# A change to a kernel

A Trainium2 kernel in raw Bass. Each change is traced through the code before it is run; then its result is given, and at the end why.

## The inputs

From the reference program:

~~~python
kernel_name = 'mk_conv_preact_d4_conv_nchw64_r2_4673d9'
~~~

The reference program's inputs, by name, type and shape:

~~~text
x: float32 [8, 32, 128, 128]
L0_conv_conv_w: float32 [32, 32, 3, 3]
L0_conv_conv_b: float32 [32]
L0_conv_bn_gamma: float32 [32]
L0_conv_bn_beta: float32 [32]
L0_conv_filt_x: float32 [1, 1, 3, 3]
L0_conv_filt_y: float32 [1, 1, 3, 3]
L1_conv_weight: float32 [32, 32, 3, 3]
L1_conv_bias: float32 [32]
L1_conv_op_w: float32 [81, 9]
L1_conv_op_b: float32 [81]
L2_conv_gate_w: float32 [1]
L2_conv_gate_b: float32 [1]
L3_conv_w1r: float32 [32, 32, 16, 16]
L3_conv_w1i: float32 [32, 32, 16, 16]
L3_conv_w2r: float32 [32, 32, 16, 16]
L3_conv_w2i: float32 [32, 32, 16, 16]
L3_conv_conv_w: float32 [32, 32, 3, 3]
L3_conv_conv_b: float32 [32]
~~~

## The kernel

This version passes the check below. Parts that the changes do not touch are left out, as marked.

~~~python
from contextlib import ExitStack
import concourse.bass as bass
from concourse import mybir
F32 = mybir.dt.float32
BF16 = mybir.dt.bfloat16
ALU = mybir.AluOpType
ACT = mybir.ActivationFunctionType
AX = mybir.AxisListType
B, C, H, W = 8, 32, 128, 128
P = 128
G = P // C
RB = H // G
PW = W + 2
CR = 4
CHUNKS = RB // CR
NPX = CR * W
TAPS = 9
STACKS = 3
COMBOS = 21
MODES = 16
KX = 2 * MODES
BIAS_ROWS = 3
PAIRS = [(0, 0), (1, 0), (2, 0), (0, 1), (1, 1), (0, 2)]
KROWS = BIAS_ROWS + TAPS * len(PAIRS)
GN_EPS = BN_EPS = 1e-5
MAG_EPS = 1e-6
START = 4
PR, PC = 3, 4
PIX = PR * PC
LANES = (PR + 2) * (PC + 2)
PHASES = PC + 2
NU = W // PC
HP = H + 1
ROWS = B * HP + 2
XROW = PHASES * NU * C
NROW = PHASES * NU
STEPS = TAPS * PIX
NV = 4
BLOCKS = -(-B * HP // (PR * 4 * NV))
FILL = 8
FILLS = -(-STEPS // FILL)
UG = 4
HALF_U = NU // 2
MAINS = 2 * NU // UG
FILL_AFTER = {0: (0,), 2: (1, 2), 3: (3,), 4: (4,), 5: (5,), 6: (6,), 7: (7,), 8: (8,), 10: (9, 10), 11: (11,), 12: (12,), 13: (13,)}
PIECES_D = (3, 7, 11, 15)
T2 = 2 * C
MIX_BANK = 4
QUAD = 4
QC = C // 4
XROWS = RB + 2
XSPAN = XROWS * PW
HALVES = 2
YPW = W + 4
CONST = {}
# ... lines 56 to 60 left out
NCONST = _at
def tap_pair(s, q):
    if s < 18:
        return (4 * (s // 9) + q, s % 9)
    k = 4 * (s - 18) + q
    return (8, k) if k < TAPS else None
def columns_of(m):
    return min(NV, (B * HP // PR - 4 * NV * m) // 4)
def first_row(m, q):
    return PR * (4 * NV * m + columns_of(m) * q)
def pieces(m):
    return [i for i in range(MAINS) if columns_of(m) == NV or i // 4 % 2 == 0]
def mains(m, i):
    return MAINS * m + len([n for n in pieces(m) if n < i])
def copies(m, i):
    by_d = len(PIECES_D) * m + len([n for n in pieces(m) if n < i and n in PIECES_D])
    return mains(m, i) - by_d, by_d
def piece_before(m, i, n):
    at = mains(m, i) - n
    m = min(at // MAINS, BLOCKS - 1)
    return m, pieces(m)[at - MAINS * m]
def fill_bank(f):
    return MIX_BANK + 2 * ((f + 1) % 2)
def fill_steps(f):
    return min(FILL, STEPS - FILL * f) // 2
class Ticks:
    def __init__(self, eng, sem):
        self.eng, self.sem, self.n = eng, sem, 0
    def inc(self, ins):
        ins.then_inc(self.sem, 1)
        self.n += 1
        return ins
    def wait(self):
        self.eng.wait_ge(self.sem, self.n)
def after(eng, sem, n):
    if n > 0:
        eng.wait_ge(sem, n)
def four_layers(nc, x, conv0_w, conv0_b, bn_gamma, bn_beta, filt_x, filt_y, conv1_w, mix1_w, conv1_b, op_rows,
                gate_w, gate_b, w1r, w1i, w2r, w2i, conv3_w, conv3_b, consts, out):
    def dram(name, shape, dt=F32):
        return nc.dram_tensor(name, shape, dt, kind="Internal")
# ... lines 102 to 111 left out
    def image_rows(t, b, n):
        return bass.AP(tensor=t, offset=(b * HP + 1) * n, ap=[[n, H], [1, n]])
    def separators(t, n):
        return bass.AP(tensor=t, offset=0, ap=[[HP * n, B + 1], [1, n]])
    def last_row(t, n):
        return bass.AP(tensor=t, offset=(ROWS - 1) * n, ap=[[n, 1], [1, n]])
    def image(t, b):
        return t[b].rearrange("c h w -> h c w")
    def layer1_image(b):
        return l1_dram.ap()[b * HP:b * HP + H]
    with ExitStack() as ctx:
        def sb(name, shape, dt=F32):
            return ctx.enter_context(nc.sbuf_tensor(name, shape, dt))
        def once(name):
            return ctx.enter_context(nc.semaphore(name))
        counted = []
        def sem(name):
            counted.append(once(name))
            return counted[-1]
        def two(name, make=once):
            return [make(name + "0"), make(name + "1")]
        arena = sb("arena", [P, 48300])
# ... lines 134 to 166 left out
        ps = ctx.enter_context(nc.psum_tensor("ps", [P, 8, NPX], F32))
        def part(at, n, rows=P):
            return arena[0:rows, at:at + n]
        def planes(at, width=W):
            return part(at, C * width).rearrange("p (c w) -> p c w", c=C)
        raw = [part(12288, 4096), part(16384, 4096)]
# ... lines 173 to 179 left out
        def phases(at):
            return part(at, XROW).rearrange("p (f u c) -> p f u c", f=PHASES, u=NU)
        xt = [planes(0), planes(22656)]
        yt = [planes(4096), planes(8192)]
        yp = [planes(12288, YPW), planes(26752, YPW)]
        xn1 = [phases(16512), phases(30976)]
        sqr = part(37120, 2048).rearrange("p (q u c) -> p q u c", q=2, u=NU)
        sq = part(39168, 2 * NPX).rearrange("p (a n) -> p a n", a=2)
        circ = part(40192, 8 * P).rearrange("p (a n) -> p a n", a=8)
        w_op = part(0, STEPS * T2).rearrange("p (s l) -> p s l", l=T2)
        ops = [part(at, STEPS * NV * NU) for at in (6912, 20736)]
        ysb = part(34560, 4 * HALF_U * STEPS).rearrange("p (t h u s) -> p t h u s", t=2, h=2, u=HALF_U)
        delta = part(41472, STEPS)
        norms = part(41580, 2 * 2 * NV * NU).rearrange("p (a t n) -> p a t n", a=2, t=2)
        w_mix = part(42092, TAPS * T2).rearrange("p (k o) -> p k o", o=T2)
        xs = part(42668, NV * HALF_U * T2).rearrange("p (e j u c) -> p e j u c", e=2, j=2, c=T2)
        stag = part(46764, NV * PR * W).rearrange("p (n a w) -> p n a w", n=NV, a=PR)
        xd = [planes(8192), planes(0), planes(4096)]
        ld = [planes(16384), planes(28996)]
        ld_first = planes(12288)
        xn3 = [planes(12288), planes(20480)]
        cpad = [part(24576 + XSPAN * n, XSPAN).rearrange("p (r w) -> p r w", w=PW) for n in range(2)]
        lo3 = part(33416, 2 * G * NPX).rearrange("p (a g n) -> p a g n", a=2, g=G)
        z = part(37512, C * 2 * KX).rearrange("p (c r x) -> p c r x", c=C, r=2)
        cs = part(39560, 2 * 2 * 4 * MODES * B).rearrange("p (r t x y b) -> p r t x y b", r=2, t=2, x=4, y=MODES)
        crossed = part(41608, 2 * NPX).rearrange("p (a n) -> p a n", a=2)
        wm = part(8192, 4 * C * 64).rearrange("p (t k m) -> p t k m", t=2, k=2 * C)
        ys = part(37512, 2048).rearrange("p (a b m) -> p a b m", a=8, b=B)
        v2 = part(8192, C * B * 2 * MODES, KX).rearrange("p (o b m) -> p o b m", o=C, b=B)
        v2b = part(31044, C * 2 * MODES, KX).rearrange("p (o m) -> p o m", o=C)
        u = part(28996, 2048).rearrange("p (m n) -> p m n", m=C // 2)
        xe = [planes(0), planes(20480), planes(24576)]
        le = [planes(4096), planes(16384), planes(32068)]
        def const(name, rows=P):
            a, b = CONST[name]
            return k[0:rows, a:b]
        dogm = const("dog").rearrange("p (a n) -> p a n", a=5)
        sobm = const("sobel").rearrange("p (a n) -> p a n", a=5)
        dftw = const("dft_w").rearrange("p (r n) -> p r n", r=2)
        idftw = const("idft_w")
        class Norm:
            def __init__(self, name, slot=0):
                self.slot = slot
                self.stats, self.mean, self.dev, self.var, self.shifted, self.root, self.out = (
                    once(f"{name}_{s}") for s in ("stats", "mean", "dev", "var", "shifted", "root", "out"))
                self.ready = once(f"{name}_ready") if name != "gn0" else None
        gn0, gn1, gn2, gn3 = Norm("gn0"), Norm("gn1"), Norm("gn2"), Norm("gn3", 2)
        const_loaded, shift_loaded, par_loaded, zero_ready, init_done, w0_loaded = (once(n) for n in (
            "const_loaded", "shift_loaded", "par_loaded", "zero_ready", "init_done", "w0_loaded"))
        zero_made, zero_stored, op_taken, op_placed, op_loaded, mix_loaded, delta_ready, ends_zero = (once(n) for n in (
            "zero_made", "zero_stored", "op_taken", "op_placed", "op_loaded", "mix_loaded", "delta_ready", "ends_zero"))
        step = once("step")
        conv0_mm, conv0_evac, conv0_stat = (once(n) for n in ("conv0_mm", "conv0_evac", "conv0_stat"))
        x_loaded, y_stored = two("x_loaded"), two("y_stored")
# ... lines 234 to 243 left out
        xd_loaded, x3_stored = ([once(f"{n}{i}") for i in range(3)] for n in ("xd_loaded", "x3_stored"))
        ld_loaded, l3_stored = two("ld_loaded"), two("l3_stored")
        x2_done, gray_mm, gray_done, dog_mm, dog_copy, sob_mm, sob_sq, mag_sum, mag_root, att_tanh, gain_done, att_mul, x3_done = (once(n) for n in (
            "x2_done", "gray_mm", "gray_done", "dog_mm", "dog_copy", "sob_mm", "sob_sq", "mag_sum", "mag_root", "att_tanh", "gain_done", "att_mul", "x3_done"))
        bands_ready, halo_ready, dfth_mm, dfth_copy, dftw_mm, dftw_copy, conv3_mm, conv3_evac = (once(n) for n in (
            "bands_ready", "halo_ready", "dfth_mm", "dfth_copy", "dftw_mm", "dftw_copy", "conv3_mm", "conv3_evac"))
        wm_loaded, spec_mm, spec_cross, spec_copy, spec_stored, spec_loaded = (once(n) for n in (
            "wm_loaded", "spec_mm", "spec_cross", "spec_copy", "spec_stored", "spec_loaded"))
        xe_loaded, le_loaded, out_stored = ([sem(f"{n}{i}") for i in range(3)] for n in ("xe_loaded", "le_loaded", "out_stored"))
        slice_done, idfth_mm, idfth_copy, idftw_mm, out_mul, out_done = (sem(n) for n in (
            "slice_done", "idfth_mm", "idfth_copy", "idftw_mm", "out_mul", "out_done"))
        def settle(eng):
            eng.nop(nofuse=True)
        block = ctx.enter_context(nc.Block())
        PARS = 8
        ZEROS = 5
        PLACED = TAPS * PR * 4
        def op_quads(m):
            n = columns_of(m) * NU
            return ops[m % 2][:, 0:STEPS * n].rearrange("p (g x s) -> p g x s", x=n, s=QUAD)
        def own_quads(m, f):
            return op_quads(m)[:, 2 * f:2 * f + -(-fill_steps(f) // 2), :, :]
        @block.sync
        def _(sp):
            def rows_in(tile, src, loaded):
                for h0 in (0, H // 2):
                    sp.dma_start(tile[h0:h0 + H // 2, :, :], src[h0:h0 + H // 2]).then_inc(loaded, 16)
            def x_in(b):
                own = x[b].rearrange("c (g r) w -> g c (r w)", g=G)
                rows = x[b].rearrange("c (g r) w -> g c r w", g=G)
                for g in range(G):
                    sp.dma_start(raw[b % 2][C * g:C * g + C, :], own[g]).then_inc(x_loaded[b % 2], 16)
                for g in range(1, G):
                    sp.dma_start(halo[C * g:C * g + C, b % 2, 0, :], rows[g - 1, :, RB - 1, :]).then_inc(x_loaded[b % 2], 16)
                    sp.dma_start(halo[C * g - C:C * g, b % 2, 1, :], rows[g, :, 0, :]).then_inc(x_loaded[b % 2], 16)
            def zeros_out():
                sp.wait_ge(zero_made, 1)
                sp.dma_start(separators(xcl, XROW), zero[0:B + 1, :]).then_inc(zero_stored, 16)
                sp.dma_start(last_row(xcl, XROW), zero[0:1, :]).then_inc(zero_stored, 16)
                sp.dma_start(separators(nimg, NROW), zero[0:B + 1, 0:NROW]).then_inc(zero_stored, 16)
                sp.dma_start(last_row(nimg, NROW), zero[0:1, 0:NROW]).then_inc(zero_stored, 16)
                sp.dma_start(w_dram.ap(), zero[:, 0:STEPS * C]).then_inc(zero_stored, 16)
            def operator_in():
                for j in range(TAPS):
                    cols = slice(18 * P, 18 * P + TAPS * C) if j == 8 else slice(TAPS * P * (j // 4), TAPS * P * (j // 4 + 1))
                    rows = op_rows[BIAS_ROWS - 1:BIAS_ROWS + TAPS, cols]
                    if j == 8:
                        own = rows.rearrange("r (k c) -> r k c", c=C)[:, :, 0:PC]
                    else:
                        own = rows.rearrange("r (k q c) -> r k q c", q=4, c=C)[:, :, j % 4, 0:PC]
                    sp.dma_start(op_dram.ap()[j], own).then_inc(op_taken, 16)
            def place_tap(j):
                dy, dx = divmod(j, 3)
                for a in range(PR):
                    col = PC * a * C + (PC + 2) * (a + dy) + dx
                    for my in range(3):
                        lane = (PC + 2) * (a + my)
                        dst = bass.AP(tensor=w_dram, offset=lane * STEPS * C + col, ap=[[PIX * C, 3 * TAPS], [STEPS * C + C + 1, PC]])
                        src = op_dram.ap()[j, 1 + 3 * my:4 + 3 * my].rearrange("r k b -> (r k) b")
                        sp.dma_start(dst, src, allow_slow_non_contiguous=True).then_inc(op_placed, 16)
                    dst = bass.AP(tensor=w_dram, offset=LANES * STEPS * C + col, ap=[[PIX * C, TAPS], [C + 1, PC]])
                    sp.dma_start(dst, op_dram.ap()[j, 0], allow_slow_non_contiguous=True).then_inc(op_placed, 16)
# ... lines 306 to 338 left out
            def norms_in(m):
                n = columns_of(m)
                for g in range(4):
                    for t in range(2):
                        rows = bass.AP(tensor=nimg, offset=first_row(m, 2 * t + g % 2) * NROW, ap=[[NU, LANES], [PR * NROW, n], [1, NU]])
                        dst = norms[C * g:C * g + LANES, m % 2, t, 0:n * NU].rearrange("p (n u) -> p n u", u=NU)
                        sp.dma_start(dst, rows).then_inc(norms_loaded[m % 2], 16)
            def pixels_in(m, half, e):
                for q in range(4):
                    for j in range(2):
                        src = bass.AP(tensor=xcl, offset=(first_row(m, q) + PR * (2 * e + j)) * XROW + HALF_U * C * half,
                                      ap=[[NU * C, LANES], [C, HALF_U], [1, C]])
                        dst = xs[C * q:C * q + LANES, e, j, :, C * (q % 2):C * (q % 2) + C]
                        sp.dma_start(dst, src).then_inc(xs_loaded[e], 16)
            def layer1_out(m):
                n = columns_of(m)
                for q in range(4):
                    dst = bass.AP(tensor=l1_dram, offset=first_row(m, q) * C * W, ap=[[W, C], [C * W, PR * n], [1, W]])
                    sp.dma_start(dst, stag[C * q:C * q + C, 0:n, :, :].rearrange("p n a w -> p (n a) w")).then_inc(l1_stored, 16)
# ... lines 358 to 396 left out
            def x1_in(t):
                sp.dma_start(xd[t % 3], x1_dram[t]).then_inc(xd_loaded[t % 3], 16)
            def l1_in(t):
                rows_in(ld_first if t == 0 else ld[t == 1], layer1_image(t), ld_loaded[t % 2])
# ... lines 401 to 423 left out
            sp.wait_ge(l1_stored, 64 * BLOCKS)
            def bands_out(t, half):
                bands = l3_dram[t].rearrange("c (g e j r) w -> e j c g (r w)", g=G, e=HALVES, j=4)
                sp.wait_ge(conv3_evac, 2 * t + half + 1)
                for j in range(4):
                    sp.dma_start(bands[half, j], lo3[C * j:C * j + C, half, :, :]).then_inc(l3_stored[half], 16)
            sp.wait_ge(x2_done, 4)
            l1_in(2)
            def weights_in():
                sp.wait_ge(x3_stored[(B - 2) % 3], 16 * ((B - 2) // 3 + 1))
                sp.wait_ge(bands_ready, B - 1)
                sp.wait_ge(dfth_mm, 4 * (B - 1))
                for r, t, w in ((0, 0, w1r), (1, 0, w1i), (0, 1, w2r), (1, 1, w2i)):
                    for q in range(4):
                        sp.dma_start(wm[C * q:C * q + C, t, C * r:C * r + C, :],
                                     w[:, :, 4 * q:4 * q + 4, :].rearrange("i o x y -> i o (x y)")).then_inc(wm_loaded, 16)
            def x3_in(b):
                sp.dma_start(xe[b % 3], x3_dram[b]).then_inc(xe_loaded[b % 3], 16)
            def l3_in(b):
                rows_in(le[b % 3], image(l3_dram, b), le_loaded[b % 3])
            for t in range(B):
                if t == B - 1:
# ... lines 446 to 448 left out
                if t >= 2:
                    bands_out(t - 2, 1)
                if t + 3 < B:
                    sp.wait_ge(x2_done, 4 * (t + 3))
# ... lines 453 to 457 left out
                if t >= 1:
                    bands_out(t - 1, 0)
            for half in range(2):
                sp.wait_ge(l3_stored[half], 64 * (B - 2))
            sp.wait_ge(x3_stored[(B - 3) % 3], 16 * ((B - 3) // 3 + 1))
            l3_in(0)
            l3_in(1)
            sp.wait_ge(gn3.out, 4 * B)
            sp.wait_ge(x3_stored[(B - 1) % 3], 16 * ((B - 1) // 3 + 1))
            x3_in(0)
            sp.wait_ge(bands_ready, B)
            sp.wait_ge(dfth_mm, 4 * B)
            x3_in(1)
            bands_out(B - 2, 1)
            sp.wait_ge(conv3_mm, 2 * (B - 1))
            x3_in(2)
            for t in range(2):
                sp.wait_ge(spec_copy, 2 * t + 2)
                for q in range(4):
                    first = MODES * t + 4 * q
                    sp.dma_start(spec_dram[first:first + 4].rearrange("x o m -> o x m"),
                                 ys[C * q:C * q + C, 4 * t:4 * t + 4, :, :].rearrange("p x b m -> p x (b m)")).then_inc(spec_stored, 16)
            sp.wait_ge(spec_stored, 16 * 8)
            sp.dma_start(arena[0:KX, 8192:8192 + C * B * 2 * MODES], spec_dram.rearrange("x o m -> x (o m)")).then_inc(spec_loaded, 16)
            for half in range(HALVES):
                bands_out(B - 1, half)
            for half in range(2):
                sp.wait_ge(l3_stored[half], 64 * B)
            l3_in(2)
            for b in range(B):
                sp.wait_ge(out_done, START + 8 * (b + 1))
                sp.dma_start(image(out, b), xe[b % 3]).then_inc(out_stored[b % 3], 16)
                if b + 3 < B:
                    l3_in(b + 3)
                if 1 <= b and b + 2 < B:
                    sp.wait_ge(out_stored[(b - 1) % 3], START + 16 * ((b - 1) // 3 + 1))
                    x3_in(b + 2)
            for b in range(B - 3, B):
                sp.wait_ge(out_stored[b % 3], START + 16 * (b // 3 + 1))
        @block.tensor
        def _(pe):
            def group_means(gn, n):
                pe.wait_ge(gn.stats, n + 1)
                after(pe, gn.shifted, n)
                for half, e in enumerate((1, 4)):
                    m = pe.matmul(ps[:, 4, 0:C], const("mean"), st[:, :, e], start=half == 0, stop=half == 1)
                m.then_inc(gn.mean, 1)
            def group_vars(gn, n):
                pe.wait_ge(gn.dev, n + 1)
                for half in range(2):
                    m = pe.matmul(ps[:, 4, 0:C], const("var"), dev[:, :, half], start=half == 0, stop=half == 1)
                m.then_inc(gn.var, 1)
            def conv(weights, tile, half, bank, taps=range(TAPS)):
                for tap in taps:
                    dy, dx = divmod(tap, 3)
                    for j in range(4):
                        r = 4 * CR * half + CR * j + dy
                        for g in range(G):
                            m = pe.matmul(ps[C * j:C * j + C, bank + g, :], weights[C * g:C * g + C, dy, dx, :],
                                          tile[C * g:C * g + C, r:r + CR, dx:dx + W], start=tap == 0, stop=tap == TAPS - 1)
                return m
# ... lines 519 to 521 left out
            def image_means(b):
                pe.wait_ge(gn0.stats, b + 1)
                after(pe, conv0_evac, 2 * (b - 1))
                pe.matmul(ps[:, 4, 0:1], const("same_o"), agg0[:, 0:1], start=True, stop=True).then_inc(gn0.mean, 1)
                pe.wait_ge(gn0.dev, b + 1)
                pe.matmul(ps[:, 5, 0:1], const("same_o"), col0[:, 2:3], start=True, stop=True).then_inc(gn0.var, 1)
            def conv0(b, half):
                pe.wait_ge(gn0.out, b + 1)
                after(pe, conv0_evac, 2 * b + half - 1)
                conv(w_conv0, xpad[b % 2], half, 4 * half).then_inc(conv0_mm, 1)
# ... lines 532 to 543 left out
            def filter5(h, n):
                pe.wait_ge(relu_done, 4 * h + n // 2 + 1)
                after(pe, c5_used, 8 * h + n - 1)
                for d in range(5):
                    m = pe.matmul(ps[:, n % 2, :], circ[:, d, :], yp[h % 2][:, 4 * n:4 * n + 4, 4 - d:4 - d + W], start=d == 0, stop=d == 4)
                m.then_inc(c5_mm, 1)
            def filter3(h, n):
                after(pe, c3_sq, 8 * h + n - 1)
                for d in range(3):
                    m = pe.matmul(ps[:, 2 + n % 2, :], circ[:, 5 + d, :], yp[h % 2][:, 4 * n:4 * n + 4, 4 - d:4 - d + W], start=d == 0, stop=d == 2)
                m.then_inc(c3_mm, 1)
# ... lines 555 to 631 left out
            def blur(t):
                pe.wait_ge(gray_done, t + 1)
                for d in range(5):
                    m = pe.matmul(ps[:, 5, W:2 * W], dogm[:, d, :], gray[:, d:d + W], start=d == 0, stop=d == 4)
                m.then_inc(dog_mm, 1)
            def sobel(t):
                pe.wait_ge(dog_copy, t + 1)
                for n, d in enumerate((0, 2)):
                    m = pe.matmul(ps[:, 5, 2 * W:3 * W], sobm[:, n, :], dog[:, d:d + W], start=n == 0, stop=n == 1)
                for d in range(3):
                    m = pe.matmul(ps[:, 5, 3 * W:4 * W], sobm[:, 2 + d, :], dog[:, d:d + W], start=d == 0, stop=d == 2)
                m.then_inc(sob_mm, 1)
            def dft_rows(t, n):
                pe.wait_ge(gn3.out, 4 * t + n + 1)
                after(pe, dfth_copy, 4 * t + n - 1)
                for c in range(QC * n, QC * n + QC):
                    at = 2 * KX * (c % QC)
                    m = pe.matmul(ps[:, 6 + n % 2, at:at + 2 * KX], xn3[t % 2][:, c, :], const("dft_h"), start=True, stop=True)
                m.then_inc(dfth_mm, 1)
            def dft_columns(t):
                pe.wait_ge(dfth_copy, 4 * (t + 1))
                after(pe, dftw_copy, 2 * t)
                for half in range(2):
                    for xx in range(4):
                        for q in range(4):
                            for r in range(2):
                                at = 256 + (4 * half + xx) * 2 * MODES
                                m = pe.matmul(ps[C * q:C * q + C, 4, at:at + 2 * MODES], z[:, :, r, MODES * half + 4 * q + xx],
                                              dftw[:, r, :], start=r == 0, stop=r == 1)
                m.then_inc(dftw_mm, 1)
            def gray_sum(t, n):
                pe.wait_ge(gn2.out, 4 * t + n + 1)
                if n == 0:
                    after(pe, sob_sq, t)
                for c in range(QC * n, QC * n + QC):
                    m = pe.matmul(ps[:, 5, 0:W], ident[:, :], xn3[t % 2][:, c, :], start=c == 0, stop=c == C - 1)
                if n == 3:
                    m.then_inc(gray_mm, 1)
            def conv3(t, half, taps):
                if taps[0] == 0:
                    if half == 0:
                        pe.wait_ge(halo_ready, t + 1)
                    after(pe, conv3_evac, 2 * t + half)
                m = conv(w_conv3, cpad[t % 2], half, 0, taps)
                if taps[-1] == TAPS - 1:
                    m.then_inc(conv3_mm, 1)
# ... lines 678 to 682 left out
            TAP_PARTS = ((0, 1, 2), (3, 4, 5), (6, 7, 8))
            for t in range(-2, B + 1):
                for n in range(4):
                    if t >= 2 and n < 2:
                        conv3(t - 2, 1, TAP_PARTS[n + 1])
                    if 0 <= t + 1 < B:
                        gray_sum(t + 1, n)
# ... lines 690 to 698 left out
                for n in range(4):
                    if 1 <= t < B and n < 3:
                        conv3(t - 1, 0, TAP_PARTS[n])
                    if 0 <= t < B:
                        dft_rows(t, n)
# ... lines 704 to 708 left out
                if 0 <= t < B:
                    if t + 2 < B:
                        pe.wait_ge(gn2.shifted, t + 3)
                    dft_columns(t)
                if 1 <= t < B:
                    conv3(t - 1, 1, TAP_PARTS[0])
            def mix_spectrum():
                for grp in range(4):
                    for m_ in range(KX):
                        x8, ky = 2 * grp + m_ // MODES, m_ % MODES
                        t, xx = divmod(x8, 4)
                        for q in range(4):
                            rows, at = slice(C * q, C * q + C), 2 * C * (q % 2)
                            m = pe.matmul(ps[at:at + 2 * C, 4 * (q // 2) + grp, 16 * m_:16 * m_ + 16], wm[rows, t, :, xx * MODES + ky],
                                          cs[rows, :, t, xx, ky, :], start=True, stop=True)
                    m.then_inc(spec_mm, 1)
            pe.wait_ge(wm_loaded, 16 * 16)
            pe.wait_ge(dftw_copy, 2 * B)
            pe.wait_ge(conv3_evac, 2 * (B - 1))
            mix_spectrum()
            pe.wait_ge(spec_copy, 4)
            for half in range(HALVES):
                conv3(B - 1, half, range(TAPS))
            pe.wait_ge(conv3_evac, 2 * B)
            with pe.Fori(0, B) as b:
                pe.wait_ge(slice_done, START + b + 1)
                for half in range(2):
                    if half == 0:
                        pe.wait_ge(idfth_copy, START + 2 * b)
                    settle(pe)
                    for j in range(8 * half, 8 * half + 8):
                        for q in range(4):
                            c, s = 2 * j + q // 2, q % 2
                            m = pe.matmul(ps[C * q:C * q + C, j // 4, H * (j % 4):H * (j % 4) + H], v2b[:, c, :],
                                          const("idft_h", KX)[:, H * s:H * s + H], start=True, stop=True)
                    m.then_inc(idfth_mm, 1)
                for half in range(2):
                    pe.wait_ge(idfth_copy, START + 2 * b + half + 1)
                    for q in range(4):
                        pe.wait_ge(out_mul, START + 8 * b + 4 * half + q - 3)
                        for c in range(16 * half + q, 16 * half + 16, 4):
                            rows, at = slice(2 * C * (c % 2), 2 * C * (c % 2) + 2 * C), W * (c % 16 // 4)
                            m = pe.matmul(ps[:, 4 + q, at:at + W], u[rows, c // 2, :], idftw[rows, :], start=True, stop=True)
                        m.then_inc(idftw_mm, 1)
        @block.scalar
        def _(act):
            for q in range(G):
                for dx in range(3):
                    act.dma_start(w_conv0[C * q:C * q + C, :, dx, :], conv0_w[C * dx:C * dx + C, :, :]).then_inc(w0_loaded, 16)
            act.wait_ge(const_loaded, 32)
            act.wait_ge(init_done, 1)
            def band_out(image, tile, half, stored):
                bands = image.rearrange("c (g e j r) w -> e j c g (r w)", g=G, e=HALVES, j=4)
                for j in range(4):
                    act.dma_start(bands[half, j], tile[C * j:C * j + C, half, :, :]).then_inc(stored[half], 16)
            for b in range(B):
                for half in range(HALVES):
                    act.wait_ge(conv0_mm, 2 * b + half + 1)
                    after(act, y_stored[half], 64 * b)
                    after(act, conv0_stat, 2 * b + half - 1)
                    for n in range(2):
                        m = nc.scalar.activation(ylo[:, half, 2 * n:2 * n + 2, :].rearrange("p g n -> p (g n)"),
                                                 ps[:, 4 * half + 2 * n:4 * half + 2 * n + 2, :].rearrange("p a n -> p (a n)"),
                                                 ACT.Identity, bias=bias[:, 0:1])
                    m.then_inc(conv0_evac, 1)
                    act.wait_ge(conv0_evac, 2 * b + half + 1)
                    band_out(y_dram[b], ylo, half, y_stored)
            def group_root(gn, n):
                act.wait_ge(gn.shifted, n + 1)
                nc.scalar.activation(root[:, :], sd[:, :], ACT.Sqrt).then_inc(gn.root, 1)
            def normalise(gn, n, q, tile, src):
                act.wait_ge(gn.ready, n + 1)
                for c in range(QC * q, QC * q + QC):
                    m = nc.scalar.activation(tile[:, c], src[:, c], ACT.Identity,
                                             scale=rstd[:, gn.slot + n % 2, c:c + 1], bias=nmr[:, gn.slot + n % 2, c:c + 1])
                m.then_inc(gn.out, 1)
            def relu(h, q):
                if q == 0:
                    act.wait_ge(yt_loaded[h % 2], 32 * (h // 2 + 1))
                    after(act, c3_mm, 8 * (h - 1))
                for c in range(QC * q, QC * q + QC):
                    m = nc.scalar.activation(yp[h % 2][:, c, 4:YPW], yt[h % 2][:, c, :], ACT.Relu, scale=bn_a[:, c:c + 1], bias=bn_b[:, c:c + 1])
                m.then_inc(relu_main, 1)
                act.wait_ge(relu_main, 4 * h + q + 1)
                tile = yp[h % 2][:, QC * q:QC * q + QC, :]
                nc.scalar.copy(tile[:, :, 0:4], tile[:, :, W:YPW]).then_inc(relu_done, 1)
            def gradient(h, n):
                act.wait_ge(c3_mm, 8 * h + n + 1)
                after(act, c3_used, 8 * h + n - 1)
                nc.scalar.activation(sq[:, n % 2, :], ps[:, 2 + n % 2, :], ACT.Square).then_inc(c3_sq, 1)
            def squares(h, q):
                if q == 0:
                    act.wait_ge(gn1.out, 4 * (h + 1))
                after(act, norm_sum, 4 * h + q - 1)
                nc.scalar.activation(sqr[:, q % 2, :, :], xn1[h % 2][:, 1 + q, :, :], ACT.Square).then_inc(norm_sq, 1)
            def norm_roots(h):
                act.wait_ge(norm_sum, 4 * (h + 1))
                after(act, norm_stored[(h - 1) % 2], 16 * ((h - 1) // 2 + 1))
                if h == 0:
                    act.wait_ge(ends_zero, 1)
                own = r2[:, :].rearrange("p (q u) -> p q u", q=PC)
                nc.scalar.activation(rn6[:, 1:1 + PC, :], own, ACT.Sqrt)
                nc.scalar.activation(rn6[:, 0, 1:NU], own[:, PC - 1, 0:NU - 1], ACT.Sqrt)
                nc.scalar.activation(rn6[:, PHASES - 1, 0:NU - 1], own[:, 0, 1:NU], ACT.Sqrt).then_inc(norm_root, 1)
            def by_phase(par):
                return xn1[par][:, 1:1 + PC, :, :].rearrange("p f u c -> p c u f")
            def by_column(tile):
                return tile.rearrange("p c (u f) -> p c u f", f=PC)
# ... lines 817 to 838 left out
            def tanh_out(m, f):
                n, sub = columns_of(m) * NU, fill_steps(f)
                act.wait_ge(fill_mm, FILLS * m + f + 1)
                after(act, main_mm, MAINS * (m - 1))
                raw_op = ps[:, fill_bank(f):fill_bank(f) + 2, 0:sub * n]
                own = own_quads(m, f)
                if sub == QUAD:
                    own = own.rearrange("p g x s -> p g (x s)")
                else:
                    own = own[:, 0].rearrange("p x (a s) -> p a x s", a=2)
                    raw_op = raw_op.rearrange("p a (x s) -> p a x s", s=sub)
                nc.scalar.activation(own, raw_op, ACT.Tanh).then_inc(fill_tanh, 1)
            def products_out(m, i):
                e, bank = i // 4 % 2, 2 * (mains(m, i) % 2)
                act.wait_ge(main_mm, mains(m, i) + 1)
                after(act, mix_mm, 2 * m + 2 * i // MAINS)
                u = UG * (i % 4)
                nc.scalar.copy(ysb[:, :, e, u:u + UG, :].rearrange("p t u s -> p t (u s)"), ps[:, bank:bank + 2, 0:UG * STEPS]).then_inc(main_out_a, 1)
            for f in range(FILLS):
                tanh_out(0, f)
# ... lines 859 to 870 left out
            def dft_out(t, n):
                act.wait_ge(dfth_mm, 4 * t + n + 1)
                if n == 0:
                    after(act, dftw_mm, t)
                nc.scalar.copy(z[:, QC * n:QC * n + QC, :, :].rearrange("p c r x -> p (c r x)"), ps[:, 6 + n % 2, :]).then_inc(dfth_copy, 1)
            def spectrum(t):
                act.wait_ge(dftw_mm, t + 1)
                sp_ = ps[:, 4, 256:256 + 8 * 2 * MODES].rearrange("p (x r y) -> p r x y", x=8, r=2)
                for r in range(2):
                    nc.scalar.activation(cs[:, r, :, :, :, t:t + 1].rearrange("p t x y b -> p (t x) (y b)"),
                                         sp_[:, r, :, :], ACT.Copy).then_inc(dftw_copy, 1)
            def conv3_out(t, half):
                act.wait_ge(conv3_mm, 2 * t + half + 1)
                after(act, l3_stored[half], 64 * t)
                for n in range(2):
                    m = nc.scalar.activation(lo3[:, half, 2 * n:2 * n + 2, :].rearrange("p g n -> p (g n)"),
                                             ps[:, 2 * n:2 * n + 2, :].rearrange("p a n -> p (a n)"),
                                             ACT.Identity, bias=bias[:, 2:3])
                m.then_inc(conv3_evac, 1)
            for t in range(-2, B + 1):
                if 0 <= t + 1 < B:
# ... lines 892 to 895 left out
                    act.wait_ge(gray_mm, t + 2)
                    nc.scalar.copy(gray[:, 2:W + 2], ps[:, 5, 0:W]).then_inc(gray_done, 1)
                if t >= 2:
                    conv3_out(t - 2, 1)
                if 0 <= t + 1 < B:
                    act.wait_ge(dog_mm, t + 2)
                    nc.scalar.copy(dog[:, 1:W + 1], ps[:, 5, W:2 * W]).then_inc(dog_copy, 1)
                    act.wait_ge(sob_mm, t + 2)
                    after(act, gain_done, t + 1)
# ... lines 905 to 915 left out
                            dft_out(t, q - 2)
                if 0 <= t + 1 < B:
                    act.wait_ge(mag_root, t + 2)
                    nc.scalar.activation(r2[:, :], rn[:, :], ACT.Tanh, scale=gate_h[:, 0:1], bias=gate_h[:, 1:2]).then_inc(att_tanh, 1)
                if 0 <= t < B:
                    dft_out(t, 2)
                if t + 2 < B:
                    group_root(gn2, t + 2)
                if 0 <= t < B:
                    dft_out(t, 3)
                if 1 <= t < B:
                    conv3_out(t - 1, 0)
                if 0 <= t < B:
                    spectrum(t)
            for grp in range(4):
                act.wait_ge(spec_mm, grp + 1)
                after(act, spec_copy, grp - 1)
                for q in range(4):
                    at = 2 * C * (q % 2) + C
                    m = nc.scalar.copy(crossed[C * q:C * q + C, grp % 2, :], ps[at:at + C, 4 * (q // 2) + grp, :])
                m.then_inc(spec_cross, 1)
            for half in range(HALVES):
                conv3_out(B - 1, half)
            act.wait_ge(spec_loaded, 16)
            with act.Fori(0, B) as b:
                act.wait_ge(idfth_mm, START + 2 * b)
                nc.scalar.copy(v2b, v2[:, :, bass.ds(b, 1), :].rearrange("p o b m -> p (o b) m")).then_inc(slice_done, 1)
                for half in range(2):
                    act.wait_ge(idfth_mm, START + 2 * b + half + 1)
                    act.wait_ge(idftw_mm, START + 8 * b)
                    for n in range(2):
                        m = nc.scalar.copy(u[:, 8 * half + 4 * n:8 * half + 4 * n + 4, :].rearrange("p a n -> p (a n)"), ps[:, 2 * half + n, :])
                    m.then_inc(idfth_copy, 1)
        @block.gpsimd
        def _(pool):
            for s in counted:
                pool.sem_inc(s, START)
            nc.gpsimd.memset(powers[:, :], -0.5)
            nc.gpsimd.memset(bsm[:, 6:7], 0.0).then_inc(init_done, 1)
            pool.wait_ge(init_done, 1)
            nc.gpsimd.memset(zero, 0.0).then_inc(zero_made, 1)
            nc.gpsimd.memset(w_mix, 0.0)
            nc.gpsimd.memset(xs, 0.0).then_inc(tiles_zero, 1)
            for b in range(B):
                pool.wait_ge(gn0.shifted, b + 1)
                nc.gpsimd.tensor_tensor(col0[:, 3:4], col0[:, 3:4], powers[:, 0:1], ALU.pow).then_inc(gn0.root, 1)
            pool.wait_ge(gn0.shifted, B + 1)
            nc.gpsimd.tensor_tensor(root[:, :], sd[:, :], powers[:, :], ALU.pow).then_inc(gn0.root, 1)
            for h in range(B):
                pool.wait_ge(gn1.out, 4 * (h + 1))
                tile = xn1[h % 2]
                nc.gpsimd.tensor_copy(tile[:, 0, 1:NU, :], tile[:, PC, 0:NU - 1, :])
                nc.gpsimd.tensor_copy(tile[:, PHASES - 1, 0:NU - 1, :], tile[:, 1, 1:NU, :]).then_inc(edge_done, 1)
                if h == B - 2:
                    pool.wait_ge(x1_stored[0], 16 * (B // 2))
                    nc.gpsimd.memset(w_op, 0.0).then_inc(op_zero, 1)
            def quarter(tile, q):
                return tile[:, QC * q:QC * q + QC, :]
            def tail_sum(i):
                tile, l1 = xd[i % 3], ld_first if i == 0 else ld[i == 1]
                pool.wait_ge(xd_loaded[i % 3], 16 * (i // 3 + 1))
                pool.wait_ge(ld_loaded[i % 2], 32 * (i // 2 + 1))
                for q in range(4):
                    nc.gpsimd.tensor_tensor(quarter(tile, q), quarter(tile, q), quarter(l1, q), ALU.add).then_inc(x2_done, 1)
            tail_sum(0)
            tail_sum(1)
            for t in range(B):
                after(pool, halo_ready, t)
                if t + 2 < B:
                    tail_sum(t + 2)
                    pool.wait_ge(x2_done, 4 * (t + 3))
                tile = cpad[t % 2]
                pool.wait_ge(bands_ready, t + 1)
                for g in range(G):
                    above, own, below = (slice(C * (n % G), C * (n % G) + C) for n in (g - 1, g, g + 1))
                    nc.gpsimd.tensor_copy(tile[own, 0, :], tile[above, RB, :])
                    m = nc.gpsimd.tensor_copy(tile[own, XROWS - 1, :], tile[below, 1, :])
                m.then_inc(halo_ready, 1)
        @block.vector
        def _(dve):
            def quarter(tile, q):
                return tile[:, QC * q:QC * q + QC, :]
            def group_stats(tile, c0, n):
                for c in range(c0, c0 + n):
                    m = nc.vector.bn_stats(st[:, c, :], tile[:, c, :])
                return m
# ... lines 1002 to 1014 left out
            def group_shift(gn, n):
                dve.wait_ge(gn.var, n + 1)
                nc.vector.tensor_scalar(sd[:, :], ps[:, 4, 0:C], GN_EPS, None, ALU.add).then_inc(gn.shifted, 1)
            def group_scale(gn, n, t):
                dve.wait_ge(gn.root, n + 1)
                t.inc(nc.vector.reciprocal(rstd[:, gn.slot + n % 2, :], root[:, :]))
                t.wait()
                nc.vector.scalar_tensor_tensor(out=nmr[:, gn.slot + n % 2, :], in0=mu[:, :], scalar=-1.0, in1=rstd[:, gn.slot + n % 2, :],
                                               op0=ALU.mult, op1=ALU.mult).then_inc(gn.ready, 1)
# ... lines 1024 to 1057 left out
            def image_stats(b):
                for half in range(HALVES):
                    dve.wait_ge(conv0_evac, 2 * b + half + 1)
                    for g in range(G):
                        m = nc.vector.bn_stats(bst[:, (HALVES * b + half) * G + g, :], ylo[:, half, g, :])
                    m.then_inc(conv0_stat, 1)
            def operator_parts():
                nc.vector.memset(norms, 1.0)
                eye = const("eye_o")
                for tap in range(TAPS):
                    dy, dx = divmod(tap, 3)
                    for a in range(PR):
                        at, lane = PIX * tap + PC * a, (PC + 2) * (a + dy) + dx
                        m = nc.vector.tensor_copy(delta[:, at:at + PC], eye[:, lane:lane + PC])
                m.then_inc(delta_ready, 1)
                dve.wait_ge(par_loaded, 16 * PARS)
                nc.vector.tensor_scalar(gate_h[:, :], gate[:, :], 0.5, None, ALU.mult)
# ... lines 1075 to 1087 left out
            def circulants(taps):
                dve.wait_ge(shift_loaded, 16 * (2 + 3 * G))
                for d in taps:
                    for a in range(5 if d < 5 else 3):
                        s = f5[:, a, d:d + 1] if d < 5 else f3[:, 3 * a + d - 5:3 * a + d - 4]
                        if a == 0:
                            t.inc(nc.vector.tensor_scalar(circ[:, d, :], shift[:, a, :], s, None, ALU.mult))
                        else:
                            t.inc(nc.vector.scalar_tensor_tensor(out=circ[:, d, :], in0=shift[:, a, :], scalar=s, in1=circ[:, d, :],
                                                                 op0=ALU.mult, op1=ALU.add))
                        t.wait()
            image_norm(0)
            for b in range(B):
# ... lines 1101 to 1107 left out
                if b in (4, 5, 6, 7):
                    circulants((2 * b - 8, 2 * b - 7))
            dve.wait_ge(conv0_stat, B * HALVES)
            nc.vector.bn_aggr(bagg[:, :], bst[:, :, :].rearrange("p a s -> p (a s)")).then_inc(bn_dev, 1)
            dve.wait_ge(bn_mat, 1)
# ... lines 1113 to 1142 left out
            def curvature(h, n):
# ... lines 1144 to 1146 left out
                dve.wait_ge(c5_mm, 8 * h + n + 1)
                nc.vector.tensor_tensor(own, own, ps[:, n % 2, :], ALU.add).then_inc(c5_used, 1)
                dve.wait_ge(c3_sq, 8 * h + n + 1)
                dve.wait_ge(c5_used, 8 * h + n + 1)
                nc.vector.tensor_tensor(own, own, sq[:, n % 2, :], ALU.add).then_inc(c3_used, 1)
                dve.wait_ge(c3_used, 8 * h + n + 1)
                m = group_stats(xt[h % 2], 4 * n, 4)
                if n == 7:
                    m.then_inc(gn1.stats, 1)
            def half_norm(h):
                dve.wait_ge(gn1.ready, h + 1)
                dve.wait_ge(xn1_stored[h % 2], 16 * (h // 2))
                for q in (2, 3):
                    for c in range(QC * q, QC * q + QC):
                        m = nc.vector.tensor_scalar(xn1[h % 2][:, 1:1 + PC, :, c].rearrange("p f u -> p u f"),
                                                    xt[h % 2][:, c, :].rearrange("p (u f) -> p u f", f=PC), rstd[:, gn1.slot + h % 2, c:c + 1],
                                                    nmr[:, gn1.slot + h % 2, c:c + 1], ALU.mult, ALU.add)
                    m.then_inc(gn1.out, 1)
            def channel_sums(h, q):
                dve.wait_ge(norm_sq, 4 * h + q + 1)
                nc.vector.tensor_reduce(r2[:, NU * q:NU * q + NU], sqr[:, q % 2, :, :], AX.X, ALU.add).then_inc(norm_sum, 1)
# ... lines 1168 to 1181 left out
            def add_delta(m, f):
                n, steps = columns_of(m) * NU, 2 * fill_steps(f)
                own = own_quads(m, f)
                d = delta[:, FILL * f:FILL * f + steps].rearrange("p (g x s) -> p g x s", x=1, s=QUAD).to_broadcast([P, steps // QUAD, n, QUAD])
                dve.wait_ge(fill_tanh, FILLS * m + f + 1)
                nc.vector.tensor_tensor(own, own, d, ALU.add).then_inc(op_done, 1)
            def mixed_out(m, half):
                n = columns_of(m)
                dve.wait_ge(mix_mm, 2 * m + half + 1)
                if half == 0:
                    after(dve, l1_stored, 64 * m)
                cols = W // 2
                for v in range(n):
                    at = HALF_U * PIX * (v // 2)
                    own = stag[:, v, :, cols * half:cols * half + cols].rearrange("p a (u b) -> p u a b", b=PC)
                    mixed = ps[:, MIX_BANK + v % 2, at:at + HALF_U * PIX].rearrange("p (u a b) -> p u a b", a=PR, b=PC)
                    done = nc.vector.tensor_scalar(own, mixed, bias[:, 1:2], None, ALU.add)
                done.then_inc(mix_out, 1)
            def products_out(m, i):
                e, bank = i // 4 % 2, 2 * (mains(m, i) % 2)
                dve.wait_ge(main_mm, mains(m, i) + 1)
                after(dve, mix_mm, 2 * m + 2 * i // MAINS)
                u = UG * (i % 4)
                nc.vector.tensor_copy(ysb[:, :, e, u:u + UG, :].rearrange("p t u s -> p t (u s)"), ps[:, bank:bank + 2, 0:UG * STEPS]).then_inc(main_out_d, 1)
# ... lines 1206 to 1219 left out
            def tail_stats(i):
                for q in range(4):
                    dve.wait_ge(x2_done, 4 * i + q + 1)
                    m = group_stats(xd[i % 3], QC * q, QC)
                m.then_inc(gn2.stats, 1)
# ... lines 1225 to 1237 left out
            def magnitude(i):
                dve.wait_ge(sob_sq, i + 1)
                after(dve, att_mul, 4 * i)
                nc.vector.scalar_tensor_tensor(out=ra[:, :], in0=r2[:, :], scalar=MAG_EPS, in1=rn[:, :], op0=ALU.add, op1=ALU.add).then_inc(mag_sum, 1)
            def attention(i):
                dve.wait_ge(att_tanh, i + 1)
                nc.vector.tensor_scalar(ra[:, :], r2[:, :], 0.5, 1.5, ALU.mult, ALU.add).then_inc(gain_done, 1)
            def bands(i):
                rows = xn3[i % 2].rearrange("p c w -> p w c")
                out_ = cpad[i % 2][:, 1:RB + 1, :].rearrange("p r w -> p w r")
                after(dve, conv3_mm, 2 * (i - 1))
                dve.wait_ge(gn3.out, 4 * (i + 1))
                nc.vector.transpose(out_[:, 1:W + 1, :], rows)
                nc.vector.transpose(out_[:, 0:1, :], rows[:, W - 1:W, :])
                nc.vector.transpose(out_[:, PW - 1:PW, :], rows[:, 0:1, :]).then_inc(bands_ready, 1)
# ... lines 1253 to 1284 left out
            for b in range(B):
                x3, l3 = xe[b % 3], le[b % 3]
                dve.wait_ge(xe_loaded[b % 3], START + 16 * (b // 3 + 1))
                dve.wait_ge(le_loaded[b % 3], START + 32 * (b // 3 + 1))
                for half in range(2):
                    for q in range(4):
                        dve.wait_ge(idftw_mm, START + 8 * b + 4 * half + q + 1)
                        def pick(tile):
                            return tile[:, 16 * half:16 * half + 16, :].rearrange("p (n q) w -> p n q w", q=4)[:, :, q, :]
                        g = ps[:, 4 + q, :].rearrange("p (n w) -> p n w", n=4)
                        nc.vector.tensor_tensor(pick(l3), pick(l3), g, ALU.mult).then_inc(out_mul, 1)
                        dve.wait_ge(out_mul, START + 8 * b + 4 * half + q + 1)
                        nc.vector.tensor_tensor(pick(x3), pick(x3), pick(l3), ALU.add).then_inc(out_done, 1)
def _by_column(w_oikk):
    import numpy as np
    return np.transpose(w_oikk, (3, 1, 2, 0)).reshape(3 * C, 3, C)
def _stacked(w_oikk):
    import numpy as np
    w = np.transpose(w_oikk.reshape(C, C, TAPS), (2, 1, 0))
    r = np.zeros((4, C, STACKS, C), w.dtype)
    for j in range(TAPS):
        r[j % 4, :, j // 4, :] = w[j]
    return r.reshape(P, STACKS, C)
def _constants():
    import numpy as np
    k = np.zeros((P, NCONST + 5 * P), np.float64)
    def put(name, a):
        lo, hi = CONST[name]
        k[:a.shape[0], lo:hi] = a
# ... lines 1314 to 1336 left out
    put("idft_w", np.tile(np.concatenate([cw, -sw, -sw, -cw], 0), (2, 1)))
# ... lines 1338 to 1340 left out
def kernel(**inputs):
# ... lines 1342 to 1358 left out
    tile4 = lambda a: np.tile(a.reshape(C, 1), (G, 1))
# ... lines 1360 to 1371 left out
    for name, a in arrays.items():
        a = np.ascontiguousarray(a)
        given["in_" + name] = a
        args.append(nc.dram_tensor("in_" + name, a.shape, mybir.dt.from_np(a.dtype), kind="ExternalInput").ap())
    args.append(nc.dram_tensor("out_0", (B, C, H, W), F32, kind="ExternalOutput").ap())
# ... lines 1377 to 1380 left out
~~~

## The check

Each version is built for the chip and then run in the instruction-level simulator with its race detector on. The run must end, and the outputs must be finite and agree with the reference within bounds. A version can fail by a data race, a semaphore race, a deadlock, NaN or inf, wrong values, a read of memory that it has not written, or a refusal by the build. The simulator fills memory that was never written with NaN and refuses most reads of bytes that still belong to an earlier tile.

## Change 1, to the kernel above

~~~diff
--- before.py
+++ after.py
@@ -206,10 +206,10 @@
         wm = part(8192, 4 * C * 64).rearrange("p (t k m) -> p t k m", t=2, k=2 * C)
         ys = part(37512, 2048).rearrange("p (a b m) -> p a b m", a=8, b=B)
         v2 = part(8192, C * B * 2 * MODES, KX).rearrange("p (o b m) -> p o b m", o=C, b=B)
-        v2b = part(31044, C * 2 * MODES, KX).rearrange("p (o m) -> p o m", o=C)
-        u = part(28996, 2048).rearrange("p (m n) -> p m n", m=C // 2)
+        v2b = part(44716, C * 2 * MODES, KX).rearrange("p (o m) -> p o m", o=C)
+        u = part(42668, 2048).rearrange("p (m n) -> p m n", m=C // 2)
         xe = [planes(0), planes(20480), planes(24576)]
-        le = [planes(4096), planes(16384), planes(32068)]
+        le = [planes(4096), planes(16384), planes(37512)]
         def const(name, rows=P):
             a, b = CONST[name]
             return k[0:rows, a:b]
@@ -479,12 +479,13 @@
                                  ys[C * q:C * q + C, 4 * t:4 * t + 4, :, :].rearrange("p x b m -> p x (b m)")).then_inc(spec_stored, 16)
             sp.wait_ge(spec_stored, 16 * 8)
             sp.dma_start(arena[0:KX, 8192:8192 + C * B * 2 * MODES], spec_dram.rearrange("x o m -> x (o m)")).then_inc(spec_loaded, 16)
-            for half in range(HALVES):
-                bands_out(B - 1, half)
-            for half in range(2):
-                sp.wait_ge(l3_stored[half], 64 * B)
+            bands_out(B - 1, 0)
             l3_in(2)
+            bands_out(B - 1, 1)
             for b in range(B):
+                if b == 1:
+                    for half in range(2):
+                        sp.wait_ge(l3_stored[half], 64 * B)
                 sp.wait_ge(out_done, START + 8 * (b + 1))
                 sp.dma_start(image(out, b), xe[b % 3]).then_inc(out_stored[b % 3], 16)
                 if b + 3 < B:
@@ -727,10 +728,9 @@
             pe.wait_ge(conv3_evac, 2 * (B - 1))
             mix_spectrum()
             pe.wait_ge(spec_copy, 4)
-            for half in range(HALVES):
-                conv3(B - 1, half, range(TAPS))
-            pe.wait_ge(conv3_evac, 2 * B)
-            with pe.Fori(0, B) as b:
+            conv3(B - 1, 0, range(TAPS))
+            pe.wait_ge(conv3_evac, 2 * B - 1)
+            def inverse(b):
                 pe.wait_ge(slice_done, START + b + 1)
                 for half in range(2):
                     if half == 0:
@@ -750,6 +750,12 @@
                             rows, at = slice(2 * C * (c % 2), 2 * C * (c % 2) + 2 * C), W * (c % 16 // 4)
                             m = pe.matmul(ps[:, 4 + q, at:at + W], u[rows, c // 2, :], idftw[rows, :], start=True, stop=True)
                         m.then_inc(idftw_mm, 1)
+            inverse(0)
+            pe.wait_ge(idfth_copy, START + 2)
+            conv3(B - 1, 1, range(TAPS))
+            pe.wait_ge(conv3_evac, 2 * B)
+            with pe.Fori(1, B) as b:
+                inverse(b)
         @block.scalar
         def _(act):
             for q in range(G):
@@ -934,18 +940,24 @@
                     at = 2 * C * (q % 2) + C
                     m = nc.scalar.copy(crossed[C * q:C * q + C, grp % 2, :], ps[at:at + C, 4 * (q // 2) + grp, :])
                 m.then_inc(spec_cross, 1)
-            for half in range(HALVES):
-                conv3_out(B - 1, half)
+            conv3_out(B - 1, 0)
             act.wait_ge(spec_loaded, 16)
-            with act.Fori(0, B) as b:
+            def image_slice(b, own):
                 act.wait_ge(idfth_mm, START + 2 * b)
-                nc.scalar.copy(v2b, v2[:, :, bass.ds(b, 1), :].rearrange("p o b m -> p (o b) m")).then_inc(slice_done, 1)
+                nc.scalar.copy(v2b, v2[:, :, own, :].rearrange("p o b m -> p (o b) m")).then_inc(slice_done, 1)
+            def columns_out(b):
                 for half in range(2):
                     act.wait_ge(idfth_mm, START + 2 * b + half + 1)
                     act.wait_ge(idftw_mm, START + 8 * b)
                     for n in range(2):
                         m = nc.scalar.copy(u[:, 8 * half + 4 * n:8 * half + 4 * n + 4, :].rearrange("p a n -> p (a n)"), ps[:, 2 * half + n, :])
                     m.then_inc(idfth_copy, 1)
+            image_slice(0, slice(0, 1))
+            columns_out(0)
+            conv3_out(B - 1, 1)
+            with act.Fori(1, B) as b:
+                image_slice(b, bass.ds(b, 1))
+                columns_out(b)
         @block.gpsimd
         def _(pool):
             for s in counted:
~~~

### Trace

1. Hunks, in order.
 - Views: `v2b` 31044→44716, `u` 28996→42668, `le[2]` 32068→37512.
 - Sync queue: `l3_in(2)` now follows only `bands_out(B - 1, 0)`. `bands_out(B - 1, 1)` comes after it, and the `l3_stored` wait for 64 * B moves to b == 1.
 - PE: conv3(7, 0), then a `conv3_evac` wait for 15, `inverse(0)`, an `idfth_copy` wait for START + 2, conv3(7, 1), a wait for 16, then `Fori(1, B)`. Banks 0-3 and 4-7 are used.
 - ACT: `conv3_out(7, 0)`, image 0's slice and columns, `conv3_out(7, 1)`, `Fori(1, B)`.

2. Extents in float32 columns.
 - `u` is 42668..44716 and `v2b` is 44716..45740 on 32 partitions. Both lie inside old `xs` (4 * 16 * 64 = 4096, so 42668..46764).
 - `stag` is 4 * 3 * 128 = 1536, ending at exactly 48300, so the new views stay inside the arena.
 - `le[2]` is 37512..41608. It covers `z` and `ys` (37512..39560) and `cs` (39560..41608). It begins where `lo3` ends (33416 + 4096 = 37512) and stops where `crossed` begins (41608).
 - `cpad[1]` is 28996..33416. None of the three moved views touches it now.

3. Can `le[2]` be loaded while `ys`, `cs` or `z` is still read?
 - For t = 1 the queue waits `sp.wait_ge(spec_copy, 2 * t + 2)`, which is 4, and then `sp.wait_ge(spec_stored, 16 * 8)`. The eight `ys` DMAs make 128, so that wait means every one has landed.
 - The `cs` readers are the `mix_spectrum` matmuls. Each group ends in `spec_mm`, ACT waits `spec_mm` grp + 1 before `spec_cross`, and four `spec_copy` counts follow the crossed data. The body that raises `spec_copy` is left out, but PE itself uses its value 4 as the release of the spectrum's PSUM.
 - `z` was read by `dft_columns`; PE waits `dftw_copy` 2 * B before the mix. That leaves no live reader when `l3_in(2)` is issued.

4. Can `u` or `v2b` meet a live layer-1 access to `xs`? The `xs` loads feed layer-1 products. The sync queue passes `sp.wait_ge(l1_stored, 64 * BLOCKS)` long before the layer-3 loop. ACT's first `v2b` write follows `spec_loaded`, which hangs on that same queue. Every layer-1 DMA and product is therefore behind it. Lines 173 to 179 are left out, and whether another arena view lives there cannot be seen.

5. Does the late conv3(7, 1) still find its input?
 - B - 1 = 7 is odd, so it reads `cpad[1]`. conv3(7, 0) waits `halo_ready` 8 earlier on the same PE queue, so the half-1 call needs no second halo wait.
 - Possible overwriters are `xe[2]` (24576..28672, only `cpad[0]`), `xe[1]` (20480..24576), `le[1]` (16384..20480) and `v2` (8192..16384). All are disjoint from 28996..33416. The old `u`, `v2b` and `le[2]` addresses would have hit it or `lo3`; the three moves remove exactly that.

6. PSUM banks 0-3 along the new order.
 - conv3(7, 0) writes them after `spec_copy` 4. ACT reads them in `conv3_out(7, 0)`, raising `conv3_evac` to 15.
 - PE waits `2 * B - 1` = 15 before `inverse(0)` writes banks `j // 4`, half 0 in 0-1 and half 1 in 2-3.
 - ACT copies them to `u` and raises `idfth_copy` to START + 1, then START + 2. PE waits START + 2 before conv3(7, 1) rewrites banks 0-3.
 - `conv3_out(7, 1)` waits `conv3_mm` 16 and raises `conv3_evac` to 16, and PE waits 2 * B = 16 before image 1.
 - Meanwhile DVE reads only `ps[:, 4 + q, :]`. The Trainium skill's PSUM page makes a collision a matter of bank and quadrant; no two engines use one here without a wait between them.

7. Accumulation: conv3(7, 1) is a whole group, start at tap 0 and stop at tap 8. Its four row groups g write separate banks, and different j write separate 32-partition quadrants. By the same PSUM page the clear reaches only the bank and quadrants written, so no open group loses its bits.

8. Is there a cycle of waits?
 - Sync reaches the `spec_dram` load with only `bands_out(B - 2, 1)` (`conv3_evac` 14) and the spectrum behind it. ACT then passes `spec_loaded`.
 - `bands_out(7, 0)` needs 15, given before ACT waits for `spec_loaded`.
 - `bands_out(7, 1)` needs 16, which needs image 0's `columns_out`, then PE's second inverse stage. That stage waits `out_mul` up to 4 + 4 + 3 - 3 = 8. DVE supplies those once `xe[0]` and `le[0]` are loaded, both issued earlier.
 - `conv3_out(7, 1)` also needs `l3_stored[1]` 64 * 7 = 448, supplied by `bands_out(6, 1)`, issued earlier. The chain ends without needing anything later on sync.

9. Can a layer-3 load read a row not stored?
 - Before `l3_in(0)` both halves wait 64 * 6 = 384, covering images 0 to 5. `conv3_out(t)` waits 64 * t before reusing `lo3`, so increments of successive images cannot mix in the count.
 - `l3_in(2)` and, at b = 0, `l3_in(3)` fall within those six. At b = 1 the wait for 512 comes first, then `l3_in(4)`; images 6 and 7 load at b = 3 and b = 4. The concurrent `bands_out(7, 1)` writes only image 7's rows.

10. Semaphore values at the seam.
 - Image 0: slice waits `idfth_mm` START = 4, given by the pool; `slice_done` becomes 5, and `inverse(0)` waits 5. `columns_out(0)` waits 5 and 6 on `idfth_mm`, and `idftw_mm` START = 4.
 - Image 1 in the loop: slice waits 6, so `v2b` is free; `columns_out` waits `idftw_mm` 12, after eight increments, so `u` is free.
 - Image 7: slice waits 18, `columns_out` waits `idftw_mm` 60, PE waits `slice_done` 12. These equal the old trips.

11. Are the new operands legal? `slice(0, 1)` yields the same shape as `bass.ds(b, 1)`. `u` rows start at partitions 0 and 64 as before, and `v2b` at partition 0; ACT reads PSUM and writes SBUF. `le[0]` reuse by `l3_in(3)` stands behind `out_done` START + 8, after DVE's last read of it.

12. Weighing: the riskiest new access is `l3_in(2)` landing on `ys` and `cs` before the last convolution half. `sp.wait_ge(spec_stored, 16 * 8)` together with the `spec_copy` wait closes it. Next is conv3(7, 1) over image 0's banks, closed by `pe.wait_ge(idfth_copy, START + 2)`. What remains open is a hidden arena view, or the home of `w_conv3`, in 37512..45740. The forecast is a pass.

Verdict before the run: it passes the check (chance of passing: 90 in 100).

### Result

The version passed the check.

## Why change 1 passed

A near version failed with a data race:

~~~text
RaceCondition: Single-core race (core 0)
READ(arena) without proper synchronization with prior op WRITE(arena) that updates le_loaded2 to 20, but this READ only waited on le_loaded2 >= 0. The prior op is SDMA packets on HWDGE queue of SP (qSPDynamicHW) engines 0,1,2,3,4,5,6,7,8,9,10,11,12,13,14,15 (#1378 on engine 0).
Prior Instruction I-1682 :  SP DMACopy out=[dt.float32@arena_set+32068:[[48300, 64], [128, 32], [1, 128]]] in=[dt.float32@l3_dram_set+1048576:[[128, 64], [16384, 32], [1, 128]]] queue=qSPDynamicHW mode=Copy oob_is_err=True cce_op=AluOpType.bypass single_packet=False ant_dge_precooked=False  update:S[le_loaded2]+=16
[cut]
~~~

From that version to this one:

~~~diff
--- before.py
+++ after.py
@@ -207,8 +207,8 @@
         ys = part(37512, 2048).rearrange("p (a b m) -> p a b m", a=8, b=B)
         v2 = part(8192, C * B * 2 * MODES, KX).rearrange("p (o b m) -> p o b m", o=C, b=B)
-        v2b = part(31044, C * 2 * MODES, KX).rearrange("p (o m) -> p o m", o=C)
-        u = part(28996, 2048).rearrange("p (m n) -> p m n", m=C // 2)
+        v2b = part(44716, C * 2 * MODES, KX).rearrange("p (o m) -> p o m", o=C)
+        u = part(42668, 2048).rearrange("p (m n) -> p m n", m=C // 2)
         xe = [planes(0), planes(20480), planes(24576)]
-        le = [planes(4096), planes(16384), planes(32068)]
+        le = [planes(4096), planes(16384), planes(37512)]
         def const(name, rows=P):
             a, b = CONST[name]
~~~

The easiest break is `l3_in(2)`, now issued before `bands_out(B - 1, 1)` and with no wait for the last convolution half. In the original kernel `sp.wait_ge(l3_stored[half], 64 * B)` stood before it, so both halves had already been computed and stored.

The near version kept `le[2]` at 32068..36164. That overlaps `cpad[1]` (28996..33416), which conv3(B - 1, 1) still reads, and the second half of `lo3` (35464..37512), which `bands_out(B - 1, 1)` reads. The message names the write: the DMA to `arena_set+32068` from `l3_dram_set+1048576`, image 2. The READ is cut off. It is likely a matmul of conv3(B - 1, 1), since the `lo3` store comes later.

The rule comes from the message: a read overlapping a DMA's write must be synchronized with it, for instance by a wait on its count or, where the read wants the old bytes, by the load waiting for the read as in the original kernel, and this read "only waited on le_loaded2 >= 0". Here `planes(37512)` makes the memory disjoint: it begins where `lo3` ends. Its former tenants `ys` and `cs` are released by the `spec_copy` and `spec_stored` waits ahead of the load.

The same hunk moves `u` and `v2b` off `cpad[1]`. At 31044..32068 ACT's `v2b` copy would have overwritten rows 16 to 23 on partitions 0 to 31, which the last half reads; `u` at 28996..31044 covered only rows 0 to 15, and the last half reads rows 16 to 33. That fault alone was not run. Whether the chip runs this version correctly was not run either.

The trace in hindsight. The forecast was right. Step 5 decided it, with step 2's extents: it says the old addresses of `u`, `v2b` and `le[2]` would have hit `cpad[1]` or `lo3`, and the near run confirms this for `le[2]`.

Step 8 is false where it says "with only `bands_out(B - 2, 1)` (`conv3_evac` 14) and the spectrum behind it": that queue also waits `gn3.out` 32, `bands_ready` 8, `dfth_mm` 32 and `conv3_mm` 14. None needs the last half, so its conclusion stands.

Step 4 checks `u` and `v2b` only; `le[2]` also covers old `delta` and part of `norms`, closed by the same `l1_stored` wait. Step 3 leans on the unprinted body raising `spec_copy`. The pass settles step 12's doubt about hidden views for the simulator only.

To carry over. When a load is moved ahead of the last reads in an arena, compute its column range against every view those late readers still use, and move the buffer or keep the wait. Then check which waits release the new range's former tenants.
